# A change to a kernel

A Trainium2 kernel in raw Bass. Each change is traced through the code before it is run; then its result is given, and at the end why.

## The kernel

This version passes the check below. Parts that the changes do not touch are left out, as marked.

~~~python
from contextlib import ExitStack
import concourse.bass as bass
from concourse import mybir
F32 = mybir.dt.float32
F32R = mybir.dt.float32r
U32 = mybir.dt.uint32
I32 = mybir.dt.int32
ALU = mybir.AluOpType
ACT = mybir.ActivationFunctionType
AX = mybir.AxisListType
P = 128
HEADS = 8
DH = 64
PAIRS = HEADS // 2
EPS = 1e-5
HI, LO = 0, 1
PASSES = ((HI, HI), (HI, LO), (LO, HI))
def build(nc, x, ctx_in, g_xattn, g_ffn, wq, wk, wv, wo, bout, gate_w, w_gate, w_up, w_down,
          ws_gate, ws_up, ws_down, out):
    B, S, H = x.shape
    _, M, C = ctx_in.shape
    INNER = HEADS * DH
    KT = H // P
    CT = 2
    CP = C // CT
    QT = S // P
    MT = INNER // P
    T = B * QT
    SCALE = DH ** -0.5
    N = B * S
    E, _, D = w_gate.shape
    KD = D // P
    TOP = 2
    R = QT * P
    SHARED = N // R
    ROUTED = N * TOP // R + E - 1
# ... lines 37 to 40 left out
    RW = H + 2
    IDC, WC = H, H + 1
    GW = 2 * KT * D
    RAW = GW + KD * H
    EARLY = 6
    xg = nc.dram_tensor("xg", (ROUTED * R, RW), F32, kind="Internal").ap()
    es = ExitStack()
    early = ExitStack()
    with es:
        def sb(name, shape, dt=F32):
            return es.enter_context(nc.sbuf_tensor(name, shape, dt))
        def sb_attn(name, shape, dt=F32):
            return early.enter_context(nc.sbuf_tensor(name, shape, dt))
        def sem(name):
            return es.enter_context(nc.semaphore(name))
        psum = es.enter_context(nc.psum_tensor("psum", [P, 8, 512], F32))
        SCORES = [psum[:, 0:2], psum[:, 2:4]]
        TURNED = [psum[:, 6:8], psum[:, 4:6]]
        BA0, BA1, BB0, BB1, BC0, BC1, BD, BE = (psum[:, n] for n in range(8))
        GATE, UP = [psum[:, 0], psum[:, 2]], [psum[:, 1], psum[:, 3]]
        YB, TXB = [psum[:, 4, 0:H], psum[:, 5, 0:H]], psum[:, 6]
# ... lines 62 to 66 left out
        xn2 = sb("xn2", [P, QT, H])
        x2T = sb("x2T", [P, 2, KT, S], F32R)
        gw_raw = sb("gw_raw", [P, KT, E])
        gw_s = sb("gw_s", [P, 2, KT, E], F32R)
        stats2 = sb("stats2", [P, QT, 6])
        mv2 = sb("mv2", [P, QT, 2])
        vare2 = sb("vare2", [P, QT])
        rstd2 = sb("rstd2", [P, QT])
        logit = sb("logit", [P, T, E])
        ones = sb("ones", [P, P])
        before = sb("before", [P, P])
        first = sb("first", [P, E])
        more = sb("more", [P, E, E])
        count_i = sb("count_i", [P, ROUTED], I32)
        count = sb("count", [P, ROUTED])
        count_r = sb("count_r", [P, E])
        etab = sb("etab", [1, ROUTED + 2], I32)
# ... lines 84 to 93 stand in the diff
        rstd = sb_attn("rstd", [P, QT])
# ... lines 95 to 100 stand in the diff
        prob = sb_attn("prob", [P, QT, HEADS, M])
        mx = sb_attn("mx", [P, QT, HEADS])
        den = sb_attn("den", [P, QT, HEADS])
        rden = sb_attn("rden", [P, QT, HEADS])
        pT = sb_attn("pT", [M, 2, HEADS, S], F32R)
        oT = sb_attn("oT", [P, 2, PAIRS, S], F32R)
        wo_s = sb_attn("wo_s", [P, 2, MT, H], F32R)
        rows = sb_attn("rows", [P, T, H])
        wstage = xr[0][:].rearrange("p t c -> p (t c)")[:, 0:4 * 1024].rearrange("p (n c) -> p n c", n=4)
        early.close()
        wgu = [sb(f"wgu{h}", [P, 2, 2 * KT, D // 2], F32R) for h in range(2)]
        wdn = [sb(f"wdn{h}", [P, 2, KD // 2, H], F32R) for h in range(2)]
        xin = sb("xin", [P, 2, QT, RW])
        tx = [sb(f"tx{n}", [P, 2, KT, R], F32R) for n in range(2)]
        meta = sb("meta", [P, 2, QT, 2])
        hid = sb("hid", [P, 2, 2 * R])
        hs = [sb(f"hs{h}", [P, 2, KD // 2, R], F32R) for h in range(2)]
        ys = sb("ys", [P, 2, QT, H])
# ... lines 119 to 159 left out
        biased = sem("biased")
        xT_done, xT_hi, xT_lo = sem("xT_done"), sem("xT_hi"), sem("xT_lo")
        cT_done, cT_hi, cT_lo = sem("cT_done"), sem("cT_hi"), sem("cT_lo")
        q_done, q_hi, q_lo = sem("q_done"), sem("q_hi"), sem("q_lo")
        k_done, k_hi, k_lo = sem("k_done"), sem("k_hi"), sem("k_lo")
        v_done, v_hi, v_lo = sem("v_done"), sem("v_hi"), sem("v_lo")
# ... lines 166 to 169 left out
        o_done, o_hi, o_lo = sem("o_done"), sem("o_hi"), sem("o_lo")
# ... lines 171 to 187 left out
        x2_done, x2_hi, x2_lo = sem("x2_done"), sem("x2_hi"), sem("x2_lo")
        l_done, l_ready = sem("l_done"), sem("l_ready")
# ... lines 190 to 195 left out
        tx_done, tx_hi, tx_lo = sem("tx_done"), sem("tx_hi"), sem("tx_lo")
        gu_done, silu_ready, h_ready = sem("gu_done"), sem("silu_ready"), sem("h_ready")
        h_hi, h_lo = sem("h_hi"), sem("h_lo")
        d_done, y_ready = sem("d_done"), sem("y_ready")
# ... lines 200 to 202 left out
        def f32(ap):
            return ap.bitcast(F32)
        def flat(ap):
            return ap.rearrange("p a b -> p (a b)")
# ... lines 207 to 210 left out
        def group_raw(e, g):
# ... lines 212 to 214 left out
            n = KD // 2 * H
            return w[:, GW + (g - 2) * n:GW + (g - 1) * n].rearrange("p (a n) -> p a n", n=H)
# ... lines 217 to 231 left out
            peeled(SHARED - 1)
            over_routed(eng, step)
        def over_routed(eng, step):
            with eng.Fori(SHARED // 2, LAST_PAIR // 2) as u:
                for p in range(2):
                    step(u * 2 + p, p, lambda d: True)
            for t in range(LAST_PAIR, TILES):
                step(t, t % 2, lambda d: True)
        def cuts(t, routed):
            return t - CUTS if routed else 1
        def has(n):
            return not isinstance(n, int) or 0 <= n < B
        def is_last(b):
# ... lines 245 to 250 stand in the diff
            peeled(0)
            peeled(1)
            with eng.Fori(1, B // 2 - 1) as g:
                for n in range(2):
                    step(g * 2 + n, n, g)
            for b in range(B - 2, B + 1):
                if b == B and before_last:
                    before_last()
                peeled(b)
        def exists(t):
            return not isinstance(t, int) or t < TILES
        block = es.enter_context(nc.Block())
        @block.sync
        def _(sp):
            def load_expert(sp, e):
                gate, up, down = (w_gate[e], w_up[e], w_down[e]) if e < E else (ws_gate, ws_up, ws_down)
                for n, w in enumerate((gate, up)):
                    sp.dma_start(raw[:, e, n * KT * D:(n + 1) * KT * D].rearrange("p (k d) -> p k d", d=D),
                                 w.rearrange("(k p) d -> p k d", p=P)).then_inc(s_raw[e], 16)
                sp.dma_start(raw[:, e, GW:RAW].rearrange("p (m h) -> p m h", h=H),
                             down.rearrange("(m p) h -> p m h", p=P)).then_inc(s_raw[e], 16)
            x_rows = x.rearrange("b (j p) h -> p (b j) h", p=P)
            sp.dma_start(rows[:, 0:QT], x_rows[:, 0:QT]).then_inc(s_x0, 16)
            def load_matrix(n, w, k):
                part = w.shape[0] // k
                sp.dma_start(wstage[0:part, n].rearrange("p (k n) -> p k n", k=k),
                             w.rearrange("(k p) n -> p k n", k=k)).then_inc(s_w[n], 16)
            def load_context(g):
                sp.wait_ge(cT_done, g)
                sp.dma_start(crow[:], ctx_in[2 * g:2 * g + 2].rearrange("b m c -> m b c")).then_inc(s_c, 16)
            load_matrix(0, wq, KT)
            load_context(0)
            load_matrix(1, wk, CT)
            sp.dma_start(rows[:, QT:T], x_rows[:, QT:T]).then_inc(s_x, 16)
            load_matrix(2, wv, CT)
            load_matrix(3, wo, MT)
            sp.dma_start(gw_raw[:], gate_w.rearrange("(k p) e -> p k e", p=P)).then_inc(s_gw, 16)
            load_context(1)
            for e in range(E, EARLY - 1, -1):
                load_expert(sp, e)
            sp.wait_ge(pad_ready, 2)
            with sp.Fori(0, ROUTED) as t:
                sp.dma_start(xg[bass.ds(t * R, R)].rearrange("(j p) c -> p j c", p=P), pad[:]).then_inc(s_pad, 16)
            sp.dma_start(out[N:N + R].rearrange("(j p) h -> p j h", p=P), pad[:, :, 0:H]).then_inc(s_zero, 16)
            def store_rows(b):
                sp.wait_ge(y_added, b + 1)
                sp.dma_start(out[bass.ds(b * S, S)].rearrange("(j p) h -> p j h", p=P),
                             rows[:, bass.ds(b * QT, QT)]).then_inc(s_rows, 16)
            def shared_rows(t):
                sp.dma_start(xin[:, t % 2, :, 0:H], xr[0][:, t * QT:(t + 1) * QT, 0:H]).then_inc(x_loaded[t % 2], 16)
            def residual(t):
                sp.dma_start(ys[:, t % 2], out[t * R:(t + 1) * R].rearrange("(j q) h -> q j h", q=P)) \
                    .then_inc(s_res[t % 2], 16)
# ... lines 304 to 318 stand in the diff
            sp.wait_ge(row0_ready, B)
            later = {0: (5, 4), 1: (3,), 2: (2,), 3: (1,), 4: (0,)}
            for t in range(SHARED):
                sp.wait_ge(tx_done, t + 1)
                if t + 2 < SHARED:
                    shared_rows(t + 2)
                if t + 1 < SHARED:
                    if t >= 1:
                        sp.wait_ge(s_stored[(t + 1) % 2], 16 * ((t + 1) // 2))
                    residual(t + 1)
                for e in later.get(t, ()):
                    if e == 1:
                        sp.wait_ge(etab_ready, 1)
                        sp.wait_ge(weight_ready, 3)
                    load_expert(sp, e)
                if t == SHARED - 2:
                    sp.wait_ge(s_slots, 16 * TOP * T)
                    slot_rows(0, 0)
                    sp.wait_ge(tx_done, SHARED)
                    slot_rows(R, 1)
                sp.wait_ge(y_ready, t + 1)
                sp.dma_start(out[t * R:(t + 1) * R].rearrange("(j q) h -> q j h", q=P), ys[:, t % 2]) \
                    .then_inc(s_stored[t % 2], 16)
            def refill(t, p, routed):
                if exists(t + 2):
                    start = t * R + (2 * R - N)
                    if not isinstance(t, int):
                        start = sp.snap(start)
                    sp.wait_ge(tx_done, t + 1)
                    sp.sem_inc(sp_passed, 1)
                    sp.wait_ge(meta_ready, t - (SHARED - 1))
                    slot_rows(start, p)
            over_routed(sp, refill)
            sp.wait_ge(s_added, 16 * QT * ROUTED)
        @block.gpsimd
        def _(pool):
# ... lines 355 to 361 left out
            pool.dma_start(bias[:], bout.partition_broadcast(P)).then_inc(s_b, 16)
# ... lines 363 to 374 left out
            def keep_rows(n):
                pool.wait_ge(xn2_ready, n + 1)
                nc.gpsimd.tensor_copy(xr[1][:, bass.ds(n * QT, QT), 0:H], xn2[:]).then_inc(row1_ready, 1)
            def normalise(b, j):
                pool.wait_ge(rden_ready, QT * b + j + 1)
                nc.gpsimd.tensor_tensor(prob[:, j], prob[:, j], rden[:, j].unsqueeze(2).to_broadcast([P, HEADS, M]),
                                        ALU.mult).then_inc(norm_ready, 1)
            def add_bias(b):
                pool.wait_ge(xn_ready, b + 1)
                r = rows[:, bass.ds(b * QT, QT)]
                nc.gpsimd.tensor_tensor(r, r, bias[:].unsqueeze(1).to_broadcast([P, QT, H]),
                                        ALU.add).then_inc(biased, 1)
# ... lines 387 to 417 left out
            nc.gpsimd.tensor_scalar(bias[:], bias[:], tg[:, 0:1], None, ALU.mult).then_inc(bias_ready, 1)
# ... lines 419 to 421 left out
            for g in (1, 2):
                pool.wait_ge(w_hi[g], 1)
                nc.gpsimd.tensor_tensor(group_split(g, LO), split_low_shared[g], f32(group_split(g, HI)),
# ... lines 425 to 429 left out
            prepare2(B - 1)
            keep_rows(B - 1)
# ... lines 432 to 446 left out
            nc.gpsimd.tensor_scalar(scale, part, tg[:, 1:2], None, ALU.mult).then_inc(weight_ready, 1)
            pool.wait_ge(weight_ready, 1)
            nc.gpsimd.tensor_tensor(xr[0][:, :, WC], top1, scale, ALU.mult).then_inc(weight_ready, 1)
            nc.gpsimd.tensor_tensor(xr[1][:, :, WC], top2, scale, ALU.mult).then_inc(weight_ready, 1)
            pool.wait_ge(weight_ready, 3)
            pool.wait_ge(id_ready, TOP)
            pool.wait_ge(row0_ready, B)
            pool.wait_ge(row1_ready, B)
# ... lines 455 to 460 left out
            def split_low(number, g, e):
                pool.wait_ge(w_hi[g], number)
                nc.gpsimd.tensor_tensor(group_split(g, LO), group_raw(e, g), f32(group_split(g, HI)),
                                        ALU.subtract).then_inc(w_lo[g], 1)
            def copy_meta(t, p):
                pool.wait_ge(x_loaded[p], (t // 2 + 1) * 16 if isinstance(t, int) else t * 8 + (16 - 8 * p))
                pool.sem_inc(pool_passed, 1)
                nc.gpsimd.tensor_copy(meta[:, p], xin[:, p, :, IDC:RW]).then_inc(meta_ready, 1)
            def tile(t, p, routed):
                if exists(t + 1):
                    e1 = expert(pool, t + 1)
                    split_low(cuts(t + 1, True), 1, e1)
                    split_low(cuts(t + 1, True), 2, e1)
                if isinstance(t, int) or routed(-1):
                    pool.wait_ge(s_added, t * (16 * QT) - 16 * QT * SHARED)
                    pool.sem_inc(pool_passed, 1)
                if exists(t + 1):
# ... lines 478 to 489 left out
            split_low(2, 1, e0)
            split_low(2, 2, e0)
# ... lines 492 to 502 left out
        def _(act):
            def matrix_high(n):
                w, part = ((wq_s, P), (wk_s, CP), (wv_s, CP), (wo_s, P))[n]
                act.wait_ge(s_w[n], 16)
                nc.scalar.copy(w[:, HI].rearrange("p k n -> p (k n)"), wstage[0:part, n]).then_inc(whi_ready, 1)
            def transposed(n):
                act.wait_ge(xT_done, n + 1)
                nc.scalar.copy(xT[:, HI].rearrange("p k s -> p (k s)"), BC1).then_inc(xT_hi, 1)
            def transposed_context(n):
                act.wait_ge(cT_done, n + 1)
                nc.scalar.copy(cT[:, HI].rearrange("p k s -> p (k s)"), BC1[0:CP, 0:CT * 2 * M]).then_inc(cT_hi, 1)
            def projected(n, i):
                act.wait_ge(q_done, 2 * n + i + 1)
                nc.scalar.mul(qT[:, HI, 2 * i:2 * i + 2].rearrange("p k s -> p (k s)"), (BA0, BA1)[i], SCALE) \
                    .then_inc(q_hi, 1)
            def projected_keys(n):
                act.wait_ge(k_done, n + 1)
                act.wait_ge(zero_ready, 1)
                for a in range(2):
                    r = slice(a * DH, (a + 1) * DH)
                    nc.scalar.copy(keys(r, HI, a), key_sums(r)).then_inc(k_hi, 1)
            def exp(b, j):
                act.wait_ge(max_ready, QT * b + j + 1)
                sc = SCORES[j][:, :, 0:4 * M].rearrange("p c (h k) -> p c h k", k=M)
                for h in range(HEADS):
                    i = nc.scalar.activation(prob[:, j, h], sc[:, h // 4, h % 4], ACT.Exp, bias=mx[:, j, h:h + 1],
                                             accum_out=den[:, j, h:h + 1])
                i.then_inc(exp_ready, 1)
            def values(b):
                act.wait_ge(v_done, b + 1)
                act.wait_ge(zero_ready, 2)
                v = vz[:, HI].rearrange("p (g a) (c d) -> p g (a c) d", a=2, c=2)[:, :, 0:4:3]
                nc.scalar.copy(v, BE[0:M].rearrange("p (g a d) -> p g a d", g=PAIRS, a=2)).then_inc(v_hi, 1)
            def turned(b):
                for i in range(2):
                    act.wait_ge(p_done, 2 * b + i + 1)
                    nc.scalar.copy(pT[:, HI, 4 * i:4 * i + 4].rearrange("p (c h) s -> p c (h s)", c=2),
                                   TURNED[i][0:M]).then_inc(p_hi, 1)
            def attended(b, i):
                act.wait_ge(o_done, 2 * b + i + 1)
                nc.scalar.copy(oT[:, HI, 2 * i:2 * i + 2].rearrange("p k s -> p (k s)"), (BD, BC0)[i]).then_inc(o_hi, 1)
            def normed(n):
                act.wait_ge(x2_done, n + 1)
                nc.scalar.copy(flat(x2T[:, HI]), BC0).then_inc(x2_hi, 1)
            def keep_rows(n):
                act.wait_ge(xn2_ready, n + 1)
                nc.scalar.copy(xr[0][:, bass.ds(n * QT, QT), 0:H], xn2[:]).then_inc(row0_ready, 1)
            def split_high(t, g, e):
# ... lines 551 to 560 stand in the diff
                    exp(b, 0)
# ... lines 562 to 569 stand in the diff
                    exp(b, 1)
                    values(b)
                if has(b - 2):
                    keep_rows(b - 2)
                if has(b + 1):
                    projected(b + 1, 0)
                if has(b - 2):
                    normed(b - 2)
                if has(b + 1):
                    projected(b + 1, 1)
                if odd and more_context(g):
                    projected_keys(g + 1)
            def shared_high():
                act.wait_ge(s_raw[E], 48)
                for g in range(4):
                    split_high(0, g, E)
            matrix_high(0)
            transposed(0)
            matrix_high(1)
            transposed_context(0)
            act.wait_ge(s_g, 32)
            nc.scalar.activation(tg[:], gx[:], ACT.Tanh).then_inc(tanh_ready, 1)
            projected(0, 0)
            projected(0, 1)
            matrix_high(2)
            projected_keys(0)
            matrix_high(3)
# ... lines 597 to 626 stand in the diff
                    nc.scalar.copy(flat(total[:]), BE[:, T * E:2 * T * E]).then_inc(counts_ready, 1)
                if e1 is not None:
                    split_high(t + 1, 1, e1)
                if not begun:
                    hidden_high(t, 1)
# ... lines 632 to 641 stand in the diff
                if e1 is not None:
                    act.wait_ge(d_done, t * 2 + 2)
                    split_high(t + 1, 3, e1)
            def all_weights():
                act.wait_ge(etab_ready, 1)
                for e in range(E):
                    act.wait_ge(s_raw[e], 48)
            over_tiles(act, tile, all_weights)
        @block.vector
        def _(dve):
            def low(dst, src, hi, done):
                nc.vector.tensor_tensor(dst, src, hi, ALU.subtract).then_inc(done, 1)
            def matrix_low(n):
                w, part = ((wq_s, P), (wk_s, CP), (wv_s, CP), (wo_s, P))[n]
                dve.wait_ge(whi_ready, n + 1)
                low(flat(w[:, LO]), wstage[0:part, n], flat(f32(w[:, HI])), wlo_ready)
# ... lines 658 to 665 left out
            def layer_norm(n):
                dve.wait_ge(stat_ready, n + 1)
                dve.wait_ge(rstd_ready, n + 1)
                dve.wait_ge(xT_done, n)
                for j in range(QT):
                    i = nc.vector.tensor_scalar(xn[:, j], rows[:, bass.ds(n * QT + j, 1)].squeeze(1), mv[:, j, 0:1],
                                                rstd[:, j:j + 1], ALU.subtract, ALU.mult)
                i.then_inc(xn_ready, 1)
            def transposed(n):
                dve.wait_ge(xT_hi, n + 1)
                low(flat(xT[:, LO]), BC1, flat(f32(xT[:, HI])), xT_lo)
            def transposed_context(n):
                dve.wait_ge(cT_hi, n + 1)
                low(flat(cT[:, LO]), BC1[0:CP, 0:CT * 2 * M], flat(f32(cT[:, HI])), cT_lo)
            def projected(n, i):
                dve.wait_ge(q_hi, 2 * n + i + 1)
                part = slice(2 * i, 2 * i + 2)
                nc.vector.scalar_tensor_tensor(
                    out=flat(qT[:, LO, part]), in0=(BA0, BA1)[i], scalar=SCALE, in1=flat(f32(qT[:, HI, part])),
                    op0=ALU.mult, op1=ALU.subtract).then_inc(q_lo, 1)
            def projected_keys(g, a):
                dve.wait_ge(k_hi, 2 * g + a + 1)
                r = slice(a * DH, (a + 1) * DH)
                nc.vector.tensor_tensor(keys(r, LO, a), key_sums(r), f32(keys(r, HI, a)), ALU.subtract) \
# ... lines 690 to 698 left out
            def values(b):
                dve.wait_ge(v_hi, b + 1)
                v = [vz[:, w].rearrange("p (g a) (c d) -> p g (a c) d", a=2, c=2)[:, :, 0:4:3] for w in (HI, LO)]
                low(v[LO], BE[0:M].rearrange("p (g a d) -> p g a d", g=PAIRS, a=2), f32(v[HI]), v_lo)
            def turned(b):
                for i in range(2):
                    dve.wait_ge(p_hi, 2 * b + i + 1)
                    q = [pT[:, w, 4 * i:4 * i + 4].rearrange("p (c h) s -> p c (h s)", c=2) for w in (HI, LO)]
                    low(q[LO], TURNED[i][0:M], f32(q[HI]), p_lo)
            def attended(b):
                for i, bank in enumerate((BD, BC0)):
                    dve.wait_ge(o_hi, 2 * b + i + 1)
                    part = slice(2 * i, 2 * i + 2)
                    low(flat(oT[:, LO, part]), bank, flat(f32(oT[:, HI, part])), o_lo)
            def add(b):
                dve.wait_ge(y_done, b + 1)
                dve.wait_ge(biased, b + 1)
                r = flat(rows[:, bass.ds(b * QT, QT)])
                nc.vector.scalar_tensor_tensor(out=r, in0=BC1, scalar=tg[:, 0:1], in1=r, op0=ALU.mult,
# ... lines 718 to 728 left out
            def layer_norm2(n):
                dve.wait_ge(stat2_ready, n + 1)
                dve.wait_ge(rstd2_ready, n + 1)
                for j in range(QT):
                    i = nc.vector.tensor_scalar(xn2[:, j], rows[:, bass.ds(n * QT + j, 1)].squeeze(1), mv2[:, j, 0:1],
                                                rstd2[:, j:j + 1], ALU.subtract, ALU.mult)
                i.then_inc(xn2_ready, 1)
            def normed(n):
                dve.wait_ge(x2_hi, n + 1)
                low(flat(x2T[:, LO]), BC0, flat(f32(x2T[:, HI])), x2_lo)
            def logits(n):
                dve.wait_ge(l_done, n + 1)
                nc.vector.tensor_copy(logit[:, bass.ds(n * QT, QT)], BC0[:, 0:QT * E].rearrange("p (j e) -> p j e", e=E)) \
# ... lines 742 to 751 stand in the diff
                if has(b):
                    maximum(b, 0)
                    maximum(b, 1)
                if has(b + 1):
                    transposed(b + 1)
                if has(b - 2):
# ... lines 758 to 768 stand in the diff
                    statistics(b + 2)
                if has(b):
                    denominator(b, 1)
                    values(b)
                if has(b + 1):
                    projected(b + 1, 0)
                if has(b - 2):
                    normed(b - 2)
                if has(b + 1):
                    projected(b + 1, 1)
                if odd and more_context(g):
                    projected_keys(g + 1, 0)
                if has(b - 1):
                    add(b - 1)
                if odd and more_context(g):
                    projected_keys(g + 1, 1)
                if has(b - 2) and not is_last(b):
# ... lines 786 to 794 stand in the diff
            statistics(0)
            layer_norm(0)
            matrix_low(0)
            transposed(0)
            matrix_low(1)
            transposed_context(0)
            projected(0, 0)
            projected(0, 1)
            dve.wait_ge(s_x, 16)
            statistics(1)
            matrix_low(2)
            projected_keys(0, 0)
            projected_keys(0, 1)
            layer_norm(1)
            matrix_low(3)
# ... lines 810 to 827 stand in the diff
                steps[0] += 1
                i.then_inc(route_step, 1)
                dve.wait_ge(route_step, steps[0])
            V = nc.vector
            s0, s1, s2, s3, s4, s5, _ = (t[:] for t in small)
            def over_e(ap):
                return ap.unsqueeze(2).to_broadcast([P, T, E])
# ... lines 835 to 841 stand in the diff
                then(V.tensor_tensor(equal[:], equal[:], first[:].unsqueeze(1).to_broadcast([P, T, E]), ALU.mult))
                then(V.tensor_reduce(s5, equal[:], AX.X, ALU.max))
                then(V.tensor_tensor(sel[k][:], equal[:], over_e(s5), ALU.is_equal))
            def softmax_and_first_choice():
                dve.wait_ge(const_ready, 8)
                V.tensor_copy(count[:], count_i[:])
                dve.wait_ge(expd, 1)
                then(V.tensor_reduce(s1, score[:], AX.X, ALU.add))
                then(V.reciprocal(s2, s1))
                then(V.tensor_tensor(score[:], score[:], over_e(s2), ALU.mult))
                then(V.tensor_scalar(first[:], count[:, 0:E], -1.0, float(E), ALU.mult, ALU.add))
                V.tensor_scalar(count_r[:], count[:, 0:E], float(R), None, ALU.mult)
                best(0, score, s0)
            def second_choice():
                then(V.scalar_tensor_tensor(out=rest[:], in0=sel[0][:], scalar=-2.0, in1=score[:], op0=ALU.mult,
# ... lines 857 to 862 left out
            def bases_and_slots():
# ... lines 864 to 868 left out
                then(V.tensor_tensor(square2[:], more[:], tiles_e[:].unsqueeze(1).to_broadcast([P, E, E]), ALU.mult))
                then(V.tensor_reduce(base_e[:], square2[:], AX.X, ALU.add))
                then(V.tensor_scalar(tiles_e[:], base_e[:], float(R), None, ALU.mult))
                dve.wait_ge(slot_step, SLOT_STEPS)
                then(V.tensor_tensor(slot[:], slot[:], tiles_e[:].unsqueeze(1).to_broadcast([P, T, E]), ALU.add))
                for k in range(TOP):
                    i = V.tensor_tensor(picked[k][:], sel[k][:], slot[:], ALU.mult)
# ... lines 876 to 888 left out
            def weigh_shared(t):
                dve.wait_ge(d_done, t * 2 + 2)
                dve.wait_ge(s_res[t % 2], 16 * (t // 2 + 1))
                for j in range(QT):
                    i = V.scalar_tensor_tensor(out=ys[:, t % 2, j], in0=YB[j], scalar=tg[:, 1:2], in1=ys[:, t % 2, j],
                                               op0=ALU.mult, op1=ALU.add)
                i.then_inc(y_ready, 1)
            def weigh(t, p, routed):
                dve.wait_ge(d_done, t * 2 + 2)
                dve.wait_ge(meta_ready, t - (SHARED - 1))
                if isinstance(t, int) and t - 2 < SHARED:
                    dve.wait_ge(s_stored[p], 16 * (SHARED // 2))
                else:
                    dve.wait_ge(s_added, t * (16 * QT) - 16 * QT * (SHARED + 1))
                for j in range(QT):
                    i = V.tensor_scalar(ys[:, p, j], YB[j], meta[:, p, j, 1:2], None, ALU.mult)
                i.then_inc(y_ready, 1)
            def tile(t, p, routed, between=None):
# ... lines 907 to 924 stand in the diff
                else:
                    weigh_shared(t)
                if exists(t + 1):
                    hidden_low(t + 1, 0)
                if e2 is not None:
                    split_low(cuts(t + 2, True), 0, e2)
            for t in range(SHARED):
                tile(t, t % 2, lambda d: t + d >= SHARED, pieces[2 * t] if 2 * t < len(pieces) else None)
                if 2 * t + 1 < len(pieces):
                    pieces[2 * t + 1]()
                if t == SHARED - 3:
                    dve.wait_ge(etab_ready, 1)
                    for e in range(E):
# ... lines 938 to 946 left out
        def _(pe):
            pe.wait_ge(ident_ready, 1)
            def transposes(n):
# ... lines 950 to 952 left out
                for k in range(KT):
                    for j in range(QT):
                        i = nc.tensor.transpose(BC1[:, k * S + j * P:k * S + j * P + P], xn[:, j, k * P:(k + 1) * P],
                                                ident[:])
                i.then_inc(xT_done, 1)
            def context_transposes(g):
                pe.wait_ge(s_c, 16 * g + 16)
                pe.wait_ge(xT_lo, 2 * g + 1)
                for k in range(CT):
                    for n in range(2):
                        i = nc.tensor.transpose(BC1[0:CP, (k * 2 + n) * M:(k * 2 + n + 1) * M],
                                                crow[:, n, k * CP:(k + 1) * CP], ident[0:M, 0:M])
# ... lines 965 to 971 left out
            def projections(n, h):
# ... lines 973 to 980 left out
                i.then_inc(q_done, 1)
            def projected_keys(g):
# ... lines 983 to 986 left out
                for m in range(MT):
                    i = product(psum[:, 2 + m // 2, (m % 2) * 2 * M:(m % 2 + 1) * 2 * M],
                                lambda a, k: wk_s[:, a, k, m * P:(m + 1) * P], lambda a, k: cT[:, a, k], range(CT))
                i.then_inc(k_done, 1)
# ... lines 991 to 999 left out
            def values(b, odd):
# ... lines 1001 to 1003 left out
                product(BE[0:M], lambda a, k: cT[:, a, k, odd * M:(odd + 1) * M], lambda a, k: wv_s[:, a, k], range(CT)) \
                    .then_inc(v_done, 1)
            def turn(b):
                pe.wait_ge(norm_ready, QT * b + QT)
                pe.wait_ge(v_lo, b + 1)
                for i in range(2):
                    if i == 1 and has(b - 1):
                        pe.wait_ge(y_added, b)
                    if i == 1 and has(b - 2):
                        pe.wait_ge(l_ready, b - 1)
                    for hh in range(4):
                        h = 4 * i + hh
                        for j in range(QT):
                            t = nc.tensor.transpose(TURNED[i][0:M, hh // 2, (hh % 2) * S + j * P:(hh % 2) * S + j * P + P],
                                                    prob[:, j, h], ident[:])
                    t.then_inc(p_done, 1)
            def attend(b):
                for i, bank in enumerate((BD, BC0)):
                    pe.wait_ge(p_lo, 2 * b + i + 1)
                    for g in range(2):
                        h = 4 * i + 2 * g
                        t = product(bank[:, g * S:(g + 1) * S], lambda a, k: vz[:, a, k],
                                    lambda a, k: pT[:, a, k], (h, h + 1))
                    t.then_inc(o_done, 1)
# ... lines 1028 to 1033 stand in the diff
                t.then_inc(y_done, 1)
            def transposes2(n):
                pe.wait_ge(xn2_ready, n + 1)
                if has(n + 1):
                    pe.wait_ge(o_lo, 2 * n + 4)
                for k in range(KT):
                    for j in range(QT):
                        i = nc.tensor.transpose(BC0[:, k * S + j * P:k * S + j * P + P], xn2[:, j, k * P:(k + 1) * P],
                                                ident[:])
                i.then_inc(x2_done, 1)
            def logits(n):
                pe.wait_ge(x2_lo, n + 1)
                pe.wait_ge(gw_lo, 1)
                for j in range(QT):
                    i = product(BC0[:, j * E:(j + 1) * E], lambda a, k: x2T[:, a, k, j * P:(j + 1) * P],
                                lambda a, k: gw_s[:, a, k], range(KT))
# ... lines 1050 to 1062 stand in the diff
                pe.wait_ge(w_lo[h], cuts(t, routed))
                pe.wait_ge(tx_lo, t + 1)
                if not isinstance(t, int) or t >= 1:
                    pe.wait_ge(h_ready, t * 2 + h - 1)
                for c, bank in ((0, GATE[h]), (1, UP[h])):
                    for m in range(KD // 2):
                        i = product(bank[:, m * R:(m + 1) * R],
                                    lambda a, k: wgu[h][:, a, c * KT + k, m * P:(m + 1) * P],
                                    lambda a, k: tx[p][:, a, k], range(KT))
                i.then_inc(gu_done, 1)
            def step(b, odd, g):
                if has(b - 1):
                    turn(b - 1)
                if has(b):
# ... lines 1077 to 1088 stand in the diff
                    projections(b + 1, 0)
                if has(b - 2):
                    transposes2(b - 2)
                if has(b + 1):
                    projections(b + 1, 1)
                if odd and more_context(g):
                    projected_keys(g + 1)
# ... lines 1096 to 1102 stand in the diff
            context_transposes(0)
            projections(0, 0)
            projections(0, 1)
            projected_keys(0)
# ... lines 1107 to 1113 stand in the diff
                m = mask[:].rearrange("p t e -> p (t e)")
                nc.tensor.matmul(BE[:, 0:T * E], before[:], m, start=True, stop=True)
                nc.tensor.matmul(BE[:, T * E:2 * T * E], ones[:], m, start=True, stop=True).then_inc(prefix_done, 1)
            def down(t, h, routed):
                pe.wait_ge(w_lo[2 + h], cuts(t, routed))
                pe.wait_ge(h_lo, t * 2 + h + 1)
                if isinstance(t, int) and t == 0 and h == 0:
                    pe.wait_ge(l_ready, B)
                elif h == 0:
                    pe.wait_ge(y_ready, t)
                for j in range(QT):
                    for m in range(KD // 2):
                        for u, (a, c) in enumerate(PASSES):
                            i = nc.tensor.matmul(YB[j], hs[h][:, a, m, j * P:(j + 1) * P], wdn[h][:, c, m],
                                                 start=(h == 0 and m == 0 and u == 0),
                                                 stop=(h == 1 and m == KD // 2 - 1 and u == 2))
# ... lines 1130 to 1145 stand in the diff
_INS = ['x', 'ctx_768', 'g_xattn', 'g_ffn', 'L0_xattn_Wq', 'L0_xattn_Wk', 'L0_xattn_Wv', 'L0_xattn_Wout',
        'L0_xattn_bout', 'L0_ffn_gate_w', 'L0_ffn_w_gate', 'L0_ffn_w_up', 'L0_ffn_w_down', 'L0_ffn_ws_gate',
        'L0_ffn_ws_up', 'L0_ffn_ws_down']
_OUT = (8, 256, 256)
_SPARE = 256
def kernel(**inputs):
    import numpy as _np
    import concourse.bacc as _bacc
    from concourse import mybir as _mybir
    from concourse.bass_utils import run_bass_kernel_spmd as _run
    nc = _bacc.Bacc("TRN2", target_bir_lowering=False, num_devices=1)
    arrays, args = {}, []
    for name in _INS:
        a = _np.ascontiguousarray(inputs[name])
# ... lines 1160 to 1165 left out
~~~

## The check

Each version is built for the chip and then run in the instruction-level simulator with its race detector on. The run must end, and the outputs must be finite and agree with the reference within bounds. A version can fail by a data race, a semaphore race, a deadlock, NaN or inf, wrong values, a read of memory that it has not written, or a refusal by the build. The simulator fills memory that was never written with NaN and refuses most reads of bytes that still belong to an earlier tile.

## Change 1, to the kernel above

~~~diff
--- before.py
+++ after.py
@@ -84,10 +84,9 @@
         pos = sb("pos", [P, TOP, T], U32)
         pad = sb("pad", [P, QT, RW])
         crow = sb_attn("crow", [M, 2, C])
+        wv_s = sb_attn("wv_s", [CP, 2, CT, INNER], F32R)
         wq_s = sb_attn("wq_s", [P, 2, KT, INNER], F32R)
         wk_s = sb_attn("wk_s", [CP, 2, CT, INNER], F32R)
-        wv_s = sb_attn("wv_s", [CP, 2, CT, INNER], F32R)
-        bias = sb_attn("bias", [P, H])
         stats = sb_attn("stats", [P, QT, 6])
         mv = sb_attn("mv", [P, QT, 2])
         vare = sb_attn("vare", [P, QT])
@@ -95,6 +94,7 @@
         xn = sb_attn("xn", [P, QT, H])
         xT = sb_attn("xT", [P, 2, KT, S], F32R)
         cT = sb_attn("cT", [CP, 2, CT, 2 * M], F32R)
+        bias = sb_attn("bias", [P, H])
         qT = sb_attn("qT", [P, 2, MT, S], F32R)
         kz = sb_attn("kz", [P, 2, PAIRS, 2, 2, M], F32R)
         vz = sb_attn("vz", [M, 2, HEADS, P], F32R)
@@ -245,6 +245,10 @@
             return isinstance(b, int) and b == B
         def more_context(g):
             return not isinstance(g, int) or g + 1 < B // 2
+        def with_first_rows(b):
+            return isinstance(b, int) and b == B - 1
+        def rows_bank(t):
+            return BC1 if isinstance(t, int) and t == 0 else TXB
         def over_batches(eng, step, before_last=None):
             def peeled(b):
                 step(b, b % 2, b // 2)
@@ -304,15 +308,17 @@
             def slot_rows(start, p):
                 sp.dma_start(xin[:, p], xg[bass.ds(start, R)].rearrange("(j q) c -> q j c", q=P)) \
                     .then_inc(x_loaded[p], 16)
-            for b in range(B - 1):
+            for b in range(B - 2):
                 store_rows(b)
                 if b % 2 == 0 and b // 2 + 2 < B // 2:
                     load_context(b // 2 + 2)
-            sp.wait_ge(v_done, B)
-            sp.wait_ge(biased, B)
+            sp.wait_ge(q_done, 2 * B)
+            sp.wait_ge(k_done, B // 2)
+            sp.wait_ge(xT_done, B)
             for t in range(2):
                 sp.wait_ge(row0_ready, t + 1)
                 shared_rows(t)
+            store_rows(B - 2)
             store_rows(B - 1)
             sp.wait_ge(s_rows, 16 * B)
             residual(0)
@@ -551,10 +557,19 @@
                 nc.scalar.copy(group_split(g, HI), group_raw(e, g)).then_inc(w_hi[g], 1)
             def rows_high(t, p):
                 act.wait_ge(tx_done, t + 1)
-                nc.scalar.copy(flat(tx[p][:, HI]), TXB).then_inc(tx_hi, 1)
+                nc.scalar.copy(flat(tx[p][:, HI]), rows_bank(t)).then_inc(tx_hi, 1)
+            def silu(t, h):
+                act.wait_ge(gu_done, t * 2 + h + 1)
+                nc.scalar.activation(hid[:, h], GATE[h], ACT.Silu).then_inc(silu_ready, 1)
+            def hidden_high(t, h):
+                act.wait_ge(h_ready, t * 2 + h + 1)
+                nc.scalar.copy(flat(hs[h][:, HI]), hid[:, h]).then_inc(h_hi, 1)
             def step(b, odd, g):
                 if has(b - 1):
                     turned(b - 1)
+                if is_last(b):
+                    act.wait_ge(biased, B)
+                    silu(0, 0)
                 if has(b + 1):
                     transposed(b + 1)
                 if has(b):
@@ -562,8 +577,10 @@
                 if has(b - 1):
                     attended(b - 1, 0)
                     attended(b - 1, 1)
+                if with_first_rows(b):
+                    rows_high(0, 0)
                 if is_last(b):
-                    rows_high(0, 0)
+                    hidden_high(0, 0)
                 if odd and more_context(g):
                     transposed_context(g + 1)
                 if has(b):
@@ -597,30 +614,27 @@
             act.wait_ge(s_gw, 16)
             nc.scalar.copy(gw_s[:, HI], gw_raw[:]).then_inc(gw_hi, 1)
             over_batches(act, step, shared_high)
-            def silu(t, h):
-                act.wait_ge(gu_done, t * 2 + h + 1)
-                nc.scalar.activation(hid[:, h], GATE[h], ACT.Silu).then_inc(silu_ready, 1)
-            def hidden_high(t, h):
-                act.wait_ge(h_ready, t * 2 + h + 1)
-                nc.scalar.copy(flat(hs[h][:, HI]), hid[:, h]).then_inc(h_hi, 1)
-            silu(0, 0)
+            rows_high(1, 1)
+            silu(0, 1)
             keep_rows(B - 1)
             normed(B - 1)
-            hidden_high(0, 0)
-            silu(0, 1)
             hidden_high(0, 1)
+            act.wait_ge(h_lo, 1)
+            silu(1, 0)
             def tile(t, p, routed):
                 e1 = expert(act, t + 1) if exists(t + 1) and routed(1) else None
                 e2 = expert(act, t + 2) if exists(t + 2) and routed(2) else None
                 late = isinstance(t, int) and t == SHARED - 1
-                if exists(t + 1) and not late:
+                begun = isinstance(t, int) and t == 0
+                if exists(t + 1) and not late and not begun:
                     rows_high(t + 1, 1 - p)
-                begun = isinstance(t, int) and t == 0
                 if begun:
                     act.wait_ge(shifted, 1)
                     nc.scalar.activation(score[:], shift[:], ACT.Exp).then_inc(expd, 1)
                 else:
                     silu(t, 1)
+                if late:
+                    rows_high(t + 1, 1 - p)
                 if isinstance(t, int) and t == 1:
                     act.wait_ge(prefix_done, 1)
                     nc.scalar.copy(flat(inside[:]), BE[:, 0:T * E])
@@ -632,10 +646,11 @@
                 if e1 is not None:
                     act.wait_ge(d_done, t * 2 + 1)
                     split_high(t + 1, 2, e1)
-                if late:
-                    rows_high(t + 1, 1 - p)
                 if exists(t + 1):
-                    silu(t + 1, 0)
+                    if begun:
+                        act.wait_ge(d_done, 1)
+                    else:
+                        silu(t + 1, 0)
                     if e2 is not None:
                         split_high(t + 2, 0, e2)
                     hidden_high(t + 1, 0)
@@ -742,10 +757,16 @@
                     .then_inc(l_ready, 1)
             def rows_low(t, p):
                 dve.wait_ge(tx_hi, t + 1)
-                low(flat(tx[p][:, LO]), TXB, flat(f32(tx[p][:, HI])), tx_lo)
+                low(flat(tx[p][:, LO]), rows_bank(t), flat(f32(tx[p][:, HI])), tx_lo)
             def split_low(number, g, e):
                 dve.wait_ge(w_hi[g], number)
                 low(group_split(g, LO), group_raw(e, g), f32(group_split(g, HI)), w_lo[g])
+            def hidden(t, h):
+                dve.wait_ge(silu_ready, t * 2 + h + 1)
+                nc.vector.tensor_tensor(hid[:, h], hid[:, h], UP[h], ALU.mult).then_inc(h_ready, 1)
+            def hidden_low(t, h):
+                dve.wait_ge(h_hi, t * 2 + h + 1)
+                low(flat(hs[h][:, LO]), hid[:, h], flat(f32(hs[h][:, HI])), h_lo)
             def step(b, odd, g):
                 if has(b - 1):
                     turned(b - 1)
@@ -758,11 +779,14 @@
                     layer_norm2(b - 2)
                 if has(b):
                     denominator(b, 0)
+                if is_last(b):
+                    hidden(0, 0)
                 if has(b - 1):
                     attended(b - 1)
+                if with_first_rows(b):
+                    rows_low(0, 0)
                 if is_last(b):
-                    rows_low(0, 0)
-                    split_low(1, 0, E)
+                    hidden_low(0, 0)
                 if odd and more_context(g):
                     transposed_context(g + 1)
                 if has(b + 2):
@@ -786,9 +810,11 @@
                     logits(b - 2)
                 if has(b - 1):
                     statistics2(b - 1)
+                if with_first_rows(b):
+                    split_low(1, 0, E)
                 if is_last(b):
+                    rows_low(1, 1)
                     split_low(1, 3, E)
-                    logits(b - 2)
                 if has(b + 2):
                     layer_norm(b + 2)
             dve.wait_ge(s_x0, 16)
@@ -810,18 +836,13 @@
             dve.wait_ge(gw_hi, 1)
             low(gw_s[:, LO], gw_raw[:], f32(gw_s[:, HI]), gw_lo)
             dve.wait_ge(tanh_ready, 1)
-            def hidden(t, h):
-                dve.wait_ge(silu_ready, t * 2 + h + 1)
-                nc.vector.tensor_tensor(hid[:, h], hid[:, h], UP[h], ALU.mult).then_inc(h_ready, 1)
-            def hidden_low(t, h):
-                dve.wait_ge(h_hi, t * 2 + h + 1)
-                low(flat(hs[h][:, LO]), hid[:, h], flat(f32(hs[h][:, HI])), h_lo)
             over_batches(dve, step)
             layer_norm2(B - 1)
-            hidden(0, 0)
+            hidden(0, 1)
+            logits(B - 2)
             normed(B - 1)
-            hidden_low(0, 0)
-            hidden(0, 1)
+            hidden_low(0, 1)
+            hidden(1, 0)
             logits(B - 1)
             steps = [0]
             def then(i):
@@ -835,7 +856,6 @@
             dve.wait_ge(l_ready, B)
             then(V.tensor_reduce(s0, logit[:], AX.X, ALU.max))
             V.tensor_tensor(shift[:], logit[:], over_e(s0), ALU.subtract).then_inc(shifted, 1)
-            hidden_low(0, 1)
             def best(k, src, top):
                 then(V.tensor_reduce(top, src[:], AX.X, ALU.max))
                 then(V.tensor_tensor(equal[:], src[:], over_e(top), ALU.is_equal))
@@ -907,18 +927,20 @@
                 e0 = expert(dve, t) if routed(0) else None
                 e2 = expert(dve, t + 2) if exists(t + 2) and routed(2) else None
                 late = isinstance(t, int) and t == SHARED - 1
-                if exists(t + 1) and not late:
+                begun = isinstance(t, int) and t == 0
+                if exists(t + 1) and not late and not begun:
                     rows_low(t + 1, 1 - p)
                 if e0 is not None:
                     split_low(cuts(t, True), 3, e0)
                 if not isinstance(t, int) or t > 0:
                     hidden(t, 1)
+                if late:
+                    rows_low(t + 1, 1 - p)
+                if not isinstance(t, int) or t > 0:
                     hidden_low(t, 1)
                 if between:
                     between()
-                if late:
-                    rows_low(t + 1, 1 - p)
-                if exists(t + 1):
+                if exists(t + 1) and not begun:
                     hidden(t + 1, 0)
                 if e0 is not None:
                     weigh(t, p, routed)
@@ -1028,6 +1050,8 @@
             def project_out(b):
                 pe.wait_ge(o_lo, 2 * b + 2)
                 pe.wait_ge(wlo_ready, 4)
+                if with_first_rows(b + 1):
+                    pe.wait_ge(tx_lo, 1)
                 for j in range(QT):
                     t = product(BC1[:, j * H:(j + 1) * H], lambda a, k: oT[:, a, k, j * P:(j + 1) * P],
                                 lambda a, k: wo_s[:, a, k], range(MT))
@@ -1050,13 +1074,11 @@
                 i.then_inc(l_done, 1)
             def rows_in(t, p):
                 pe.wait_ge(x_loaded[p], (t // 2 + 1) * 16 if isinstance(t, int) else t * 8 + (16 - 8 * p))
-                if isinstance(t, int) and t == 0:
-                    pe.wait_ge(o_lo, 2 * B - 1)
-                else:
+                if not isinstance(t, int) or t > 0:
                     pe.wait_ge(tx_lo, t)
                 for k in range(KT):
                     for j in range(QT):
-                        i = nc.tensor.transpose(TXB[:, k * R + j * P:k * R + j * P + P], xin[:, p, j, k * P:(k + 1) * P],
+                        i = nc.tensor.transpose(rows_bank(t)[:, k * R + j * P:k * R + j * P + P], xin[:, p, j, k * P:(k + 1) * P],
                                                 ident[:])
                 i.then_inc(tx_done, 1)
             def gate_up(t, p, h, routed):
@@ -1077,12 +1099,14 @@
                     scores(b, odd, g)
                 if has(b + 1):
                     transposes(b + 1)
+                if is_last(b):
+                    gate_up(0, 0, 0, False)
                 if has(b - 1):
                     attend(b - 1)
-                if is_last(b):
-                    rows_in(0, 0)
                 if has(b) and has(b - 1):
                     values(b, odd)
+                if with_first_rows(b):
+                    rows_in(0, 0)
                 if odd and more_context(g):
                     context_transposes(g + 1)
                 if has(b + 1):
@@ -1096,7 +1120,8 @@
                 if has(b - 1):
                     project_out(b - 1)
                 if is_last(b):
-                    gate_up(0, 0, 0, False)
+                    rows_in(1, 1)
+                    gate_up(0, 0, 1, False)
                 if has(b - 2):
                     logits(b - 2)
             transposes(0)
@@ -1107,7 +1132,7 @@
             values(0, 0)
             over_batches(pe, step)
             transposes2(B - 1)
-            gate_up(0, 0, 1, False)
+            gate_up(1, 1, 0, False)
             logits(B - 1)
             def count_prefixes():
                 pe.wait_ge(mask_ready, 1)
@@ -1130,16 +1155,17 @@
                 i.then_inc(d_done, 1)
             def tile(t, p, routed):
                 late = isinstance(t, int) and t == SHARED - 1
-                if exists(t + 1) and not late:
+                begun = isinstance(t, int) and t == 0
+                if exists(t + 1) and not late and not begun:
                     rows_in(t + 1, 1 - p)
-                if not isinstance(t, int) or t > 0:
+                if not begun:
                     gate_up(t, p, 1, routed(0))
+                if late:
+                    rows_in(t + 1, 1 - p)
                 down(t, 0, routed(0))
                 if isinstance(t, int) and t == 1:
                     count_prefixes()
-                if late:
-                    rows_in(t + 1, 1 - p)
-                if exists(t + 1):
+                if exists(t + 1) and not begun:
                     gate_up(t + 1, 1 - p, 0, routed(1))
                 down(t, 1, routed(0))
             over_tiles(pe, tile)
~~~

### Trace

1. The diff in order.
 - Allocation: `wv_s` moves ahead of `wq_s`; `bias` moves behind `cT`. The overlays on `wgu`, `wdn`, `xin`, `tx`, `hid` shift.
 - Helpers: `with_first_rows(b)` (b == B-1) and `rows_bank(t)` (BC1 for tile 0, else TXB).
 - SP: six row stores, then waits on `q_done`, `k_done`, `xT_done`, then `shared_rows(0)`, `shared_rows(1)`, then the last two stores.
 - ACT: `rows_high(0,0)` in step 7; `silu(0,0)` and `hidden_high(0,0)` in step 8; `rows_high(1,1)`, `silu(0,1)`, `silu(1,0)` after the loop.
 - DVE: `hidden(0,0)`, `hidden_low(0,0)` and `rows_low(1,1)` in step 8; `split_low(1,0,E)` in step 7; `logits(B-2)` leaves step 8 and goes after `layer_norm2(B-1)` and `hidden(0,1)`.
 - PE: `rows_in(0,0)` in step 7 into BC1; `tx_lo` wait in `project_out`; `gate_up(0,0,0)` early in step 8; `rows_in(1,1)` and `gate_up(0,0,1)` late in step 8; `gate_up(1,1,0)` after the loop.
 - The tile 0 bodies lose the work that was pulled forward.

2. Sizes. The output shape gives B=8, S=H=256, so KT=QT=2, MT=4, R=256, SHARED=8. GATE[h] as one bank holds (KD/2)*256 columns, and `hid` has 2*R, so KD=4. Bytes: `wgu` 8192 each, `wdn` 4096 each, `xin` 24576–28704, `tx0` 28704–32800, `tx1` 32800–36896, `hid` 36928–41024. With K = 8C for `crow`: `wv_s` K to K+8192, `wq_s` to K+16384, `wk_s` to K+24576, statistics 80 bytes, `xn` 2048, `xT` 4096, then `cT`, `bias`, `qT`. CP ≤ 128 means K ≤ 2048.

3. Does the DMA into `xin` strike live bytes? For K up to 2048 it meets `wk_s`, the statistics, `xn` and perhaps the start of `xT`. `sp.wait_ge(k_done, B // 2)` covers `wk_s`; `sp.wait_ge(xT_done, B)` covers `xn` and, through `xn_ready`, `mv` and `rstd`; `sp.wait_ge(q_done, 2 * B)` covers `xT`. `wv_s` now lies under `wgu`, so dropping `v_done` is covered there instead: ACT runs `values(7)`, which waits `v_done` 8, before `shared_high`. Closed.

4. Does `tx0`, `tx1` or `hid` strike `cT`, `bias` or `qT`? PE issues `values(7)` before `rows_in(0,0)`, and the Trainium skill's TensorE page states that matmuls complete in program order, so `tx_done` 1 implies the `cT` reads ended. `bias` is closed by `act.wait_ge(biased, B)` ahead of `silu(0,0)` and `rows_high(1,1)`. `qT` was read by `scores(7)`, before `gu_done` 1.

5. Is BC1 (bank 5) free for `rows_in(0,0)` in step 7? `turn(6)` wrote TURNED[1], banks 4 and 5; `attend(6)` with i=1 waited `p_lo` 14, so both readers are finished. `project_out(6)` is the next writer: `with_first_rows(7)` is true there and it waits `tx_lo` 1. Steps 6 and 8 give `project_out(5)` and `project_out(7)`, and neither matches. No context transpose runs in step 7, since g+1 = 4 is not below 4. Closed.

6. Can step 7 or 8 deadlock? `rows_in(0,0)` needs SP past `y_added` 6 (DVE step 6), `q_done` 16 (PE step 6) and `k_done` 4 (PE step 5): all earlier. DVE's `split_low(1,0,E)` at the end of step 7 waits `w_hi[0]`, given by ACT's `shared_high` after its own step 7, which needs nothing from DVE step 8. `gate_up(0,0,0)` then has `w_lo[0]` 1 and `tx_lo` 1. Banks 0 and 1 are free because `turn(7)` waited `norm_ready` 16, behind both exponentials. ACT `silu(0,0)` gets `gu_done` 1, DVE `hidden(0,0)` gets `silu_ready` 1, and attend follows. Part of Pool's step is left out, but `add_bias(7)` itself only waits `xn_ready`. No cycle appears in the printed lines.

7. End of PE step 8: `rows_in(1,1)` writes bank 6; `project_out(7)` had waited `o_lo` 16, so BD was drained. `gate_up(0,0,1)` writes banks 2 and 3, free since `exp(7,1)`. Then `logits(6)` writes BC0 (bank 4) after `x2_lo` 7 and raises `l_done` to 7.

8. Who reads that BC0 result, and before what? Previously DVE step 8 held `logits(b-2)` for b=8, so the copy out of BC0 preceded `layer_norm2(B-1)`. Now the order on DVE after the loop is
 `layer_norm2(B - 1)`, `hidden(0, 1)`, `logits(B - 2)`.
 `layer_norm2(7)` raises `xn2_ready` to 8. `logits(6)` waits `l_done` 7, then runs `nc.vector.tensor_copy(logit[...], BC0[:, 0:QT * E]...)`, raising `l_ready` to 7.

9. What holds the next PE writer of BC0? After its loop PE runs `transposes2(B - 1)`, printed whole:
 `pe.wait_ge(xn2_ready, n + 1)`, then `if has(n + 1): pe.wait_ge(o_lo, 2 * n + 4)`.
 With n=7, `has(8)` is false, so only `xn2_ready` ≥ 8 remains. The transposes write all 512 columns of BC0. No `l_ready` wait stands between PE's `logits(6)` and this write; `turn(b)` carries one only for TURNED[1], and its last call, `turn(7)`, asked for `l_ready` 6, i.e. logits(5).

10. Could another chain order them? `xn2_ready` 8 used to imply logits(6) had been read, because DVE issued the copy earlier. Now it fires two instructions sooner. `hidden(0,1)` waits `silu_ready` 2, from ACT on `gu_done` 2, which PE gave before its own `logits(6)`: nothing there holds PE back. After `xn2_ready` 8, PE may write bank 4 at once while DVE is busy with a 512-column multiply before copying. The copy and the transposes are unordered. The Trainium skill's PSUM page says a TensorE write and a VectorE read of one bank and quadrant at once is a hardware error, and that colliding reads mostly get wrong data.

11. Remaining places, briefly. `silu(1,0)` rewrites `hid[:,0]` after `act.wait_ge(h_lo, 1)`; `gu_done` counts 1, 2, 3 match (0,0), (0,1), (1,0). `gate_up(1,1,0)` waits `h_ready` 1 before rewriting banks 0 and 1. Tile 0 skips what was done early, so those counts stay aligned.

12. Weighing: layout, BC1 sharing and the pulled-forward tile work close. The moved `logits(B-2)` loses the order that `xn2_ready` carried, leaving a BC0 read by DVE and a write by PE with nothing between them on any schedule. Stale or wrong gate logits would follow, but the race detector should meet the unordered pair first. Forecast: a data race on PSUM bank 4.

Verdict before the run: it fails with a data race (chance of passing: 4 in 100).

### Result

The version failed with a data race.

~~~text
PsumBankConflict: PSUM bank conflict (core 0): DVE READ(psum) and the earlier PE WRITE(psum) both use PSUM bank 4, partitions 0-31, and nothing orders them: the earlier instruction is PE instruction #1260 and engine DVE is only synchronized with PE instructions through #1256.
Prior Instruction I-3972 :  PE Matmult out=[dt.float32@psum_set+2432:[[4096, 128], [1, 128]]] in=[dt.float32@ident_set:[[128, 128], [1, 128]], dt.float32@xn2_set+384:[[512, 128], [1, 128]]] start_tensor_calc=True stop_tensor_calc=True is_transpose=True tile_size=(128, 128) tile_position=(0, 0)  update:S[x2_done]++1
Current Instruction I-2182 : DVE TensorCopy wait:S[l_done]>=7 out=[dt.float32@logit_set+96:[[128, 128], [1, 16]]] in=[dt.float32@psum_set+2048:[[4096, 128], [1, 16]]]  update:S[l_ready]++1
~~~

## Trying a fix

Steps 8 to 10 of the trace found this. PE #1260 is the last transpose of `transposes2(7)`; the DVE copy at `l_done` 7 is `logits(6)`, ordered only through PE #1256. A PE wait for `l_ready` 7 keeps the early DVE order; no other printed writer needs one.

~~~diff
--- before.py
+++ after.py
@@ -1061,4 +1061,6 @@
                 if has(n + 1):
                     pe.wait_ge(o_lo, 2 * n + 4)
+                else:
+                    pe.wait_ge(l_ready, n)
                 for k in range(KT):
                     for j in range(QT):
~~~

Only n = 7 takes the new branch, so the copy ends before the transposes write bank 4. DVE reaches it after `xn2_ready` 8 and `silu_ready` 2; the latter rests on `gu_done` 2, issued earlier by PE, so no cycle forms. The increment of `l_ready` to 8 needs `l_done` 8, after this wait. The remaining risk is a second race in the overlays or in left-out Pool lines, hidden until now. Chance of passing: 86 in 100.

The patched version passed the check.

The pass confirms that DVE's copy is now ordered before PE's transposes, and that the added wait closes no cycle. The patch cures the fault and keeps the new DVE order. It also keeps `transposes2(7)` from overlapping `hidden(0, 1)`, which DVE runs ahead of the copy. Placing `logits(B - 2)` ahead of `layer_norm2(B - 1)` is another place to mend, not run. The patched version was not run on a chip.

## Why change 1 failed

The deciding rule, from the Trainium skill's PSUM page and the message, is that a PE write and a DVE read of one bank and quadrant must be ordered. Before the change the copy stood in DVE's step 8, ahead of `layer_norm2(B - 1)`, so the wait on `xn2_ready` in `transposes2` also stood for the finished copy. A chip could be harmed: an overlap raises a collision, in which reads mostly return wrong data, and a PE write that lands before the copy replaces the logits outright.

The trace in hindsight. Steps 8 to 10 hold and decided it.

Step 4 is incomplete: its `biased` wait stands after `rows_high(0, 0)`, so it does not show that `tx0` misses `bias`. C and M are not printed, so the addresses stay open. The patched version keeps that layout and order, and its pass shows no fault there in the simulator. The same pass covers the step 6 cycle check, which rested partly on left-out Pool lines.

To carry over. When a PSUM evacuation is moved later on its engine, list the semaphores that engine raises between the old and new place, and check whether the bank's next writer relied on one of them, directly or through another engine, to know the bank was free.
